# A change to a kernel

A Trainium2 kernel in raw Bass for eight cores. Each change is traced through the code before it is run; then its result is given, and at the end why.

## The inputs

From the reference program:

~~~python
kernel_name = 'mk_prb_d1_jaxref_2048_6b2b9b'
def setup_inputs(seed: int = 0):
    np.random.seed(seed)
    _w = jnp.asarray
    def _L0_attn_setup():
        import jax, jax.numpy as jnp
        import numpy as np
        B, S, DM = (2, 2048, 2048)
        H, KVH, HD = (16, 4, 128)
        REP = H // KVH
        ROPE_BASE = 10000.0
        EPS = 1e-06
        def _rope_tables(seq_len, dim):
            inv_freq = 1.0 / ROPE_BASE ** (jnp.arange(0, dim, 2, dtype=jnp.float32) / dim)
            t = jnp.arange(seq_len, dtype=jnp.float32)
            freqs = jnp.outer(t, inv_freq)
            emb = jnp.concatenate([freqs, freqs], -1)
            return (jnp.cos(emb), jnp.sin(emb))
        def _rotate_half(x):
            d = x.shape[-1] // 2
            return jnp.concatenate([-x[..., d:], x[..., :d]], axis=-1)
        key = jax.random.key(seed)
        k0, k1, k2, k3, k4 = jax.random.split(key, 5)
        w = lambda k, o, i: jax.random.normal(k, (o, i), jnp.float32) * (1.0 / np.sqrt(i))
        return {'x': jax.random.normal(k0, (B, S, DM), jnp.float32), 'Wq': w(k1, H * HD, DM), 'Wk': w(k2, KVH * HD, DM), 'Wv': w(k3, KVH * HD, DM), 'Wo': w(k4, DM, H * HD)}
    _L0_attn_in = _L0_attn_setup()
    def _L0_ffn_setup():
        import jax, jax.numpy as jnp
        import numpy as np
        E = 8
        TOP_K = 2
        H = 2048
        I = 1408
        SI = 5632
        key = jax.random.key(seed)
        ks = jax.random.split(key, 9)
        s = lambda fan_in: 1.0 / np.sqrt(fan_in)
        return {'hidden_states': jax.random.normal(ks[0], (4, 2048, H), dtype=jnp.float32), 'router_w': jax.random.normal(ks[1], (E, H), dtype=jnp.float32) * s(H), 'w_gate': jax.random.normal(ks[2], (E, H, I), dtype=jnp.float32) * s(H), 'w_up': jax.random.normal(ks[3], (E, H, I), dtype=jnp.float32) * s(H), 'w_down': jax.random.normal(ks[4], (E, I, H), dtype=jnp.float32) * s(I), 'sw_gate': jax.random.normal(ks[5], (H, SI), dtype=jnp.float32) * s(H), 'sw_up': jax.random.normal(ks[6], (H, SI), dtype=jnp.float32) * s(H), 'sw_down': jax.random.normal(ks[7], (SI, H), dtype=jnp.float32) * s(SI), 'shared_gate_w': jax.random.normal(ks[8], (H,), dtype=jnp.float32) * s(H)}
    _L0_ffn_in = _L0_ffn_setup()
    _d = {
        "L0_attn_x": _L0_attn_in["x"],
        "L0_attn_Wq": _L0_attn_in["Wq"],
        "L0_attn_Wk": _L0_attn_in["Wk"],
        "L0_attn_Wv": _L0_attn_in["Wv"],
        "L0_attn_Wo": _L0_attn_in["Wo"],
        "L0_ffn_router_w": _L0_ffn_in["router_w"],
        "L0_ffn_w_gate": _L0_ffn_in["w_gate"],
        "L0_ffn_w_up": _L0_ffn_in["w_up"],
        "L0_ffn_w_down": _L0_ffn_in["w_down"],
        "L0_ffn_sw_gate": _L0_ffn_in["sw_gate"],
        "L0_ffn_sw_up": _L0_ffn_in["sw_up"],
        "L0_ffn_sw_down": _L0_ffn_in["sw_down"],
        "L0_ffn_shared_gate_w": _L0_ffn_in["shared_gate_w"],
    }
    _x0 = _d["L0_attn_x"]
    _d["L0_attn_x"] = jax.random.normal(jax.random.fold_in(jax.random.key(seed), 1), (4, 2048, 2048), dtype=_x0.dtype)
    del _x0
    return _d
~~~

## The kernel

This version passes the check below. Parts that the changes do not touch are left out, as marked.

~~~python
import contextlib
import numpy as np
import concourse.bass as bass
import concourse.mybir as mybir
from concourse.bass_utils import run_bass_kernel_spmd
F32 = mybir.dt.float32
BF16 = mybir.dt.bfloat16
I32 = mybir.dt.int32
AF = mybir.ActivationFunctionType
ALU = mybir.AluOpType
AX = mybir.AxisListType
B, S, DM = 4, 2048, 2048
H, KVH, HD = 16, 4, 128
NT = 1024
TCH = NT // 128
ICH = DM // 128
NE, IFF, SI = 8, 1408, 5632
IFCH = IFF // 128
NUNIT = 12
LN_EPS = 1e-5
ATT_EPS = 1e-6
# ... lines 22 to 28 stand in the diff
    j = NFULL
    while True:
        worst = max([min(VM - 1, (2 * NT - VM * full) // (j - full + 1))
# ... lines 32 to 38 left out
VSIZE = visit_sizes()
NV = len(VSIZE)
VSUB = [(n + 127) // 128 for n in VSIZE]
# ... lines 42 to 44 left out
PIECE = 2048
# ... lines 46 to 49 left out
EARLY = 4
def make_schedule():
    visit = []
    for j in range(NV):
        steps = [("rx", 0, s) for s in range(VSUB[0])] if j == 0 else []
        steps += [("rg", j, i) for i in range(IFCH)]
        for ft in range(4):
            steps.append(("rd", j, ft))
            if j + 1 < NV and j + 1 != EARLY and ft < VSUB[j + 1]:
                steps.append(("rx", j + 1, ft))
# ... lines 60 to 66 stand in the diff
        first = 2 * oc
        q = oc - N_PK // 2
        cell = [("pj", first, 0)]
        more = min(first - 1 - rotated, 3) if q >= 2 else 0
        cell += [("rt", rotated + k, 0) for k in range(min(more, 2))]
        cell.append(("pj", first + 1, 0))
        cell += [("rt", rotated + k, 0) for k in range(2, more)]
        rotated += max(more, 0)
# ... lines 75 to 81 stand in the diff
    for c in range(TCH):
        k = TCH + c
        cells += [[("sc", c, 0)],
                  [("sc", c, 1), ("nu", c, 0), ("kt", k, 0)],
                  [("sc", c, 2), ("nu", c, 1), ("sm", k, 0)],
# ... lines 87 to 93 stand in the diff
        want = len(early) * max(n + 1 - ahead, 0) // (len(cells) - ahead)
        while given < want:
            order.append(early[given])
# ... lines 97 to 104 stand in the diff
    def cost(step):
        kind, a, _ = step
        if kind == "rx":
# ... lines 108 to 137 left out
SCHED = make_schedule()
def step_groups(step):
    kind, a, _ = step
# ... lines 141 to 143 left out
    kind, a, b = step
# ... lines 145 to 161 left out
    elif _k in ("rd", "sd"):
# ... lines 163 to 168 left out
def build_program():
# ... lines 170 to 183 left out
    d_cos = nc.dram_tensor("cosT", [128, NT], F32, kind="ExternalInput")
    d_sin = nc.dram_tensor("sinT", [128, NT], F32, kind="ExternalInput")
    d_cosp = nc.dram_tensor("cosTp", [128, NT], F32, kind="ExternalInput")
    d_sinp = nc.dram_tensor("sinTp", [128, NT], F32, kind="ExternalInput")
    d_mask = nc.dram_tensor("maskJI", [128, 128], F32, kind="ExternalInput")
    d_id32 = nc.dram_tensor("id32", [128, 128], F32, kind="ExternalInput")
    d_rmat = nc.dram_tensor("rmat", [128, 128], F32, kind="ExternalInput")
    d_tri = nc.dram_tensor("tri", [128, 128], F32, kind="ExternalInput")
# ... lines 192 to 198 stand in the diff
    XN = nc.alloc_sbuf_tensor("XN", [128, ICH * NT], BF16)
    A1 = nc.alloc_sbuf_tensor("A1", [128, max(IFCH * NT + IFCH * VM, H * NT)], BF16)
    KV = nc.alloc_sbuf_tensor("KV", [128, KVH * NT + TCH * KVH * 129], BF16)
    KV32 = KV.bitcast(F32)
    ST = nc.alloc_sbuf_tensor("ST", [128, 3 * 512 + 2 * KVH * 129], BF16)
    KTOK, STS, ZR = ST[:, 0:512], ST[:, 512:1024], ST[:, 1024:1536]
    ST32 = ST.bitcast(F32)
    STS0 = 768
    U = nc.alloc_sbuf_tensor("U", [128, 5632], F32)
    UB = U.bitcast(BF16)
    U32I = U.bitcast(I32)
    WA = nc.alloc_sbuf_tensor("WA", [128, 12288], BF16)
    WA32 = WA.bitcast(F32)
    GS = nc.alloc_sbuf_tensor("GS", [128, 2 * 512], F32)
    GSB = GS.bitcast(BF16)
    MASK = nc.alloc_sbuf_tensor("MASK", [128, 128], F32)
    ID32 = nc.alloc_sbuf_tensor("ID32", [128, 128], F32)
    IDB = nc.alloc_sbuf_tensor("IDB", [128, 128], BF16)
    RMAT = nc.alloc_sbuf_tensor("RMAT", [128, 128], BF16)
    PMASK = nc.alloc_sbuf_tensor("PMASK", [128, 1], F32)
    RT32 = nc.alloc_sbuf_tensor("RT32", [128, ICH * (NE + 1)], F32)
# ... lines 220 to 225 stand in the diff
    RC = nc.alloc_sbuf_tensor("RC", [128, N_CONST], F32)
# ... lines 227 to 233 stand in the diff
    TRASH = nc.alloc_sbuf_tensor("TRASH", [128, 2048], BF16)
# ... lines 235 to 248 stand in the diff
    def vt(lo, hi):
        return KV[:, KVH * NT + lo:KVH * NT + hi]
    HR0 = IFCH * NT
    IDX0 = 5120
    def xg(j, lo, hi):
        return OAB[:, lo:hi] if j < EARLY else KV[:, lo:hi]
    def hr(j, lo, hi):
# ... lines 256 to 270 stand in the diff
    REC = GS[:, 512:1024]
    def yrow(k):
        return (KV32[:, 0:2048], KV32[:, 2048:4096], A1_32[:, HR0 // 2:HR0 // 2 + 2048], YST[:, :])[k]
# ... lines 274 to 283 left out
    def heads(g, c):
        return bass.AP(A1, 4 * g * NT + c * 128, [[A1.shape[1], 128], [NT, 4], [1, 128]])
    def g3(t, col):
# ... lines 287 to 296 stand in the diff
    PAIRS = [[2, 3], [5, 6]]
    WO_BANK = [2, 3, 5, 6]
    WO_CT = [5, 6, 7, 0, 1, 2, 3, 4]
    st = contextlib.ExitStack()
    with st:
        def sem(name):
            return st.enter_context(nc.semaphore(name))
        s_c32, s_cbf = sem("c32_loaded"), sem("cbf_loaded")
# ... lines 305 to 316 stand in the diff
        s_pev, s_rot, s_rotev = sem("proj_evicted"), sem("rot_mm"), sem("rot_evicted")
        s_sin, s_rmin, s_rexp, s_rfin = sem("rope_sin"), sem("rope_min"), sem("rope_exp"), sem("rope_done")
        s_vev = sem("v_evicted")
        s_ktp, s_ktev = sem("k_transposed"), sem("k_tok_evicted")
        s_smm, s_sacc = sem("state_mm"), sem("state_added")
        s_stcp = sem("state_copied")
# ... lines 323 to 332 stand in the diff
        s_xrow = [sem("x_row%d_loaded" % i) for i in range(2)]
        s_xe, s_rsil, s_rh, s_yev = sem("x_evicted"), sem("r_silu_done"), sem("r_h_done"), sem("y_evicted")
        s_yst = [sem("y_store%d_done" % i) for i in range(4)]
        s_yg, s_cb = [sem("y_gather%d_done" % i) for i in range(4)], sem("combined")
# ... lines 337 to 373 stand in the diff
                if before(n, "pj"):
# ... lines 375 to 386 stand in the diff
                w = piece(p if i % 2 == 0 else p - 1)
                for ic in range(ICH):
                    ins = t.matmul(PS[2 + i % 2][:, :], w[:, ic * 128:(ic + 1) * 128],
                                   src[:, ic * NT + tt * 512:ic * NT + tt * 512 + 512],
                                   start=(ic == 0), stop=(ic == ICH - 1))
                ins.then_inc(s_grp, 1)
            def rotate(i):
                t.wait_ge(s_pev, i + 1)
                if i:
                    t.wait_ge(s_rotev, i)
                t.matmul(PS[5][:, :], RMAT[:, :], rope_item(i)[3], start=True, stop=True).then_inc(s_rot, 1)
            def v_project(n, ph, ct):
                src = XN if ph else A1
# ... lines 400 to 406 left out
                for ic in range(ICH):
                    ins = t.matmul(PS[2 + ct % 2][:, :], src[:, ic * NT + ct * 128:ic * NT + ct * 128 + 128],
# ... lines 409 to 411 left out
            def rank():
# ... lines 413 to 417 left out
                for k in range(TCH):
                    ins = t.matmul(PS[6][:, TCH * NE:TCH * NE + NE], ONES[:, :], MSK[:, k * NE:(k + 1) * NE],
                                   start=(k == 0), stop=(k == TCH - 1))
                ins.then_inc(s_rank, 1)
            def turn_k(n, k):
# ... lines 423 to 428 left out
                for g in range(KVH):
                    ins = t.transpose(PT[:, g * 128:(g + 1) * 128], kf(g * NT + c * 128, g * NT + c * 128 + 128),
                                      IDB[:, :])
                ins.then_inc(s_ktp, 1)
            def state(k, half):
# ... lines 434 to 441 left out
                for g in (2 * half, 2 * half + 1):
                    ins = t.matmul(PS[6][:, (g % 2) * 129:(g % 2 + 1) * 129], KTOK[:, g * 128:(g + 1) * 128],
# ... lines 444 to 497 left out
            def routed_gate_up(j, i, n, p):
# ... lines 499 to 507 left out
                for ic in range(ICH):
                    ins = t.matmul(bank[:, 0:nt], piece(p)[:, ic * 128:(ic + 1) * 128],
# ... lines 510 to 514 left out
                bank = PS[RBANK[(2 * k + 1) % 3]]
                for ic in range(ICH):
                    ins = t.matmul(bank[:, 0:nt], piece(p + 1)[:, ic * 128:(ic + 1) * 128],
                                   xg(j, ic * VM, ic * VM + nt), start=(ic == 0), stop=(ic == ICH - 1))
                ins.then_inc(s_grp, 1)
            def routed_down(j, ft, n, p):
# ... lines 521 to 523 left out
                for sub in range(VSUB[j]):
# ... lines 525 to 527 left out
                    for i in range(IFCH):
                        ins = t.matmul(PS[RBANK[dq % 3]][:, :], hr(j, i * VM + sub * 128, i * VM + sub * 128 + 128),
# ... lines 530 to 532 left out
            def shared_gate_up(u, i, n, p):
# ... lines 534 to 538 left out
                for tt in range(2):
# ... lines 540 to 542 left out
                    for half in range(2):
                        if tt == 0:
                            loaded(p + half)
                        for ic in range(ICH):
                            ins = t.matmul(PS[PAIRS[k % 2][half]][:, :], piece(p + half)[:, ic * 128:(ic + 1) * 128],
                                           XN[:, ic * NT + tt * 512:ic * NT + tt * 512 + 512],
                                           start=(ic == 0), stop=(ic == ICH - 1))
                        ins.then_inc(s_grp, 1)
            def shared_down(u, ft, n, p):
# ... lines 552 to 555 left out
                for ctg in range(4):
# ... lines 557 to 559 left out
                    for i in range(IFCH):
                        for k in range(2):
                            ct = 2 * ctg + k
                            ins = t.matmul(PS[PAIRS[q % 2][k]][:, :],
                                           A1[:, i * NT + ct * 128:i * NT + ct * 128 + 128],
# ... lines 565 to 571 stand in the diff
                p = PIECE0[n]
                if kind == "pj":
# ... lines 574 to 601 left out
        def prog_vector(v):
            v.memset(bass.AP(KV, KVH * NT + 128, [[KV.shape[1], 128], [129, TCH * KVH], [1, 1]]), 1.0)
# ... lines 604 to 661 stand in the diff
                v.drain()
                v.reduce_max(T2[:, 16:24], g3(TOP, 192), axis=AX.X)
# ... lines 664 to 688 left out
            def assign_slots():
# ... lines 690 to 755 left out
                for lo, hi, step in ((0, 22, 22 * 128), (22, 30, 8 * 128), (30, 34, 4 * 128)):
                    ins = v.scalar_tensor_tensor(
                        bc(U32I, IDX0 + lo, 34, NV, 1, hi - lo), bc(GSR, R_EV, 1, NV, 0, hi - lo), float(step),
                        bc(RC, C_CT, 0, NV, 1, hi - lo), ALU.mult, ALU.add)
                ins.then_inc(s_route, 1)
            def rope(n):
                kind, oc, tt, d = rope_item(n)
                v.wait_ge(s_csm if kind != "pk" else s_csp, 32)
                v.wait_ge(s_pev, n + 1)
                if n:
# ... lines 766 to 772 stand in the diff
                v.drain()
                v.tensor_scalar(GSB[:, 512:1024], GSB[:, 0:512], 0.0, None, ALU.min).then_inc(s_rmin, 1)
# ... lines 775 to 778 left out
                if kind == "pk":
                    v.tensor_tensor(GSB[:, 0:512], GSB[:, 0:512], GSB[:, 512:1024], ALU.add)
                    v.drain()
# ... lines 782 to 791 stand in the diff
                    v.wait_ge(s_stcp, k - TCH + 1)
                o = ST32[:, STS0 + half * 258:STS0 + half * 258 + 258]
                v.drain()
                v.tensor_tensor(o, o, PS[6][:, 0:258], ALU.add).then_inc(s_sacc, 1)
            def mask(c, g):
# ... lines 797 to 801 left out
                v.tensor_tensor(am, bass.AP(PS[2], 0, [[PS[2].shape[1], 128], [128, 4], [1, 128]]),
                                bass.AP(MASK, 0, [[MASK.shape[1], 128], [0, 4], [1, 128]]), ALU.mult).then_inc(s_am, 1)
            def heads_out(c, g):
                q = KVH * c + g
                v.wait_ge(s_den, q + 1)
                v.tensor_tensor(heads(g, c), bass.AP(PS[3], 0, [[PS[3].shape[1], 128], [128, 4], [1, 128]]),
                                bass.AP(GS, 512, [[GS.shape[1], 128], [128, 4], [1, 128]]), ALU.mult).then_inc(s_oev, 1)
# ... lines 809 to 815 left out
            def routed_x(xs, j, sub, g):
                cols = min(128, VSIZE[j] - sub * 128)
                for hh in range(2):
                    v.wait_ge(s_grp, g + hh + 1)
                    dst = OAB if j < EARLY else KV
# ... lines 821 to 836 left out
            def shared_add(u, ft, g):
                v.wait_ge(s_sig, 1)
                v.drain()
                for ctg in range(4):
                    q = 4 * (4 * u + ft) + ctg
                    v.wait_ge(s_grp, g + ctg + 1)
                    for k in range(2):
                        ct = 2 * ctg + k
                        o = oa(ct, ft * 512, (ft + 1) * 512)
                        v.scalar_tensor_tensor(o, PS[PAIRS[q % 2][k]][:, :], SIG[:, ct:ct + 1], o,
                                               ALU.mult, ALU.add).then_inc(s_dev, 1)
            def combine(ct):
                for k in range(2):
# ... lines 850 to 852 left out
                    v.scalar_tensor_tensor(oa(ct), yrow(b), T2[:, 16 + 8 * k + ct:17 + 8 * k + ct], oa(ct),
                                           ALU.mult, ALU.add).then_inc(s_cb, 1)
            xs = 0
            for n, (kind, a, b) in enumerate(SCHED):
                g = GROUP0[n]
                if kind == "rk":
# ... lines 859 to 866 stand in the diff
                    mask(a, b)
                elif kind == "nu":
# ... lines 869 to 880 left out
                elif kind == "cb":
                    combine(a)
# ... lines 883 to 942 stand in the diff
                s.wait_ge(s_ktp, k + 1)
                if k:
                    s.wait_ge(s_smm, 2 * k)
                s.copy(KTOK, PT[:, 0:KVH * 128]).then_inc(s_ktev, 1)
            def copy_state(c):
                s.wait_ge(s_init, 1)
                s.wait_ge(s_sacc, 2 * (TCH + c))
                if c:
                    s.wait_ge(s_num, KVH * c)
# ... lines 952 to 954 left out
                s.copy(bass.AP(ST, 1024, [[ST.shape[1], 128], [128, KVH], [1, 128]]),
                       bass.AP(ST32, STS0 + 128, [[w, 128], [129, KVH], [0, 128]])).then_inc(s_stcp, 1)
# ... lines 957 to 982 left out
            def routed_y(j, ft, g):
                for sub in range(VSUB[j]):
                    dq = 4 * sum(VSUB[:j]) + ft * VSUB[j] + sub
                    s.wait_ge(s_grp, g + sub + 1)
                    if dq >= 4:
                        s.wait_ge(s_yst[dq % 4], 16 * (dq // 4))
                    s.copy(YST[:, (dq % 4) * 512:(dq % 4 + 1) * 512], PS[RBANK[dq % 3]][:, :]).then_inc(s_yev, 1)
# ... lines 990 to 994 left out
            for n, (kind, a, b) in enumerate(SCHED):
                g = GROUP0[n]
                if kind == "pj":
# ... lines 998 to 1003 stand in the diff
                    copy_state(a)
                elif kind == "nu":
# ... lines 1006 to 1013 left out
                    shared_silu(a, b, g)
        def prog_gpsimd(g):
# ... lines 1016 to 1053 stand in the diff
                g.indirect_dma_start(piece(n, width), None, src.ap(),
                                     bass.IndirectOffsetOnAxis(ap=U32I[:, col:col + 1], axis=0)
                                     ).then_inc(s_piece[n % NRING], 16)
            def load_piece(n, src, row, width=PIECE):
                slot_free(n)
                g.dma_start(piece(n, width), src[row * 128:(row + 1) * 128, :]).then_inc(s_piece[n % NRING], 16)
# ... lines 1060 to 1063 left out
            def gather_y(ct):
                if ct == 0:
                    g.wait_ge(s_grp, GROUP0[LAST_ROUTED + 1])
                    for k in range(4):
                        g.wait_ge(s_yst[k], 16 * ((4 * sum(VSUB) - k + 3) // 4))
# ... lines 1069 to 1105 left out
        def prog_sync(sy):
            sy.dma_start(MASK[:, :], d_mask.ap()).then_inc(s_c32, 16)
            sy.dma_start(ID32[:, :], d_id32.ap()).then_inc(s_c32, 16)
            sy.dma_start(PMASK[:, :], d_pmask.ap()).then_inc(s_c32, 16)
            sy.dma_start(RT32[:, :], d_rtT.ap()).then_inc(s_c32, 16)
            sy.dma_start(RC[:, :], d_const.ap()).then_inc(s_c32, 16)
            for ct in range(TCH):
                sy.dma_start(oa(ct), d_x[ct * 128:(ct + 1) * 128, :]).then_inc(s_xm[ct], 16)
            sy.wait_ge(s_zt, 1)
            for ct in range(TCH):
# ... lines 1116 to 1125 stand in the diff
            def load_x(xs):
                sy.dma_start(xrow(xs), d_xg[X_ROW[xs]:X_ROW[xs] + 128, :]).then_inc(s_xrow[xs % 2], 16)
            def store_y(j, ft):
                for sub in range(VSUB[j]):
# ... lines 1130 to 1133 left out
                    sy.wait_ge(s_yev, dq + 1)
                    sy.dma_start(d_y[row:row + 128, ft * 512:(ft + 1) * 512],
                                 YST[:, (dq % 4) * 512:(dq % 4 + 1) * 512]).then_inc(s_yst[dq % 4], 16)
            def store_out(ft):
                for ct in range(TCH):
                    if ft == 0:
                        sy.wait_ge(s_cb, 2 * ct + 2)
# ... lines 1141 to 1162 stand in the diff
                        load_x(xs + 2)
                    xs += 1
                elif kind == "rd":
# ... lines 1166 to 1168 left out
            sy.wait_ge(s_out, 16 * 4 * TCH)
# ... lines 1170 to 1187 left out
def make_in_maps(inputs):
# ... lines 1189 to 1192 left out
    wo = np.asarray(inputs["L0_attn_Wo"], dtype=np.float32)
# ... lines 1194 to 1243 left out
        hh = core % 2
# ... lines 1245 to 1266 left out
        hh = core % 2
        out[b, hh * NT:(hh + 1) * NT, :] = res.results[core]["out"]
    return out
~~~

## The check

Each version is built for the chip and then run in the instruction-level simulator with its race detector on. The run must end, and the outputs must be finite and agree with the reference within bounds. A version can fail by a data race, a semaphore race, a deadlock, NaN or inf, wrong values, a read of memory that it has not written, or a refusal by the build. The simulator fills memory that was never written with NaN and refuses most reads of bytes that still belong to an earlier tile.

## Change 1, to the kernel above

~~~diff
--- before.py
+++ after.py
@@ -22,7 +22,7 @@
 ROPE_BASE = 10000.0
 N_PK, N_Q, N_K = 2 * KVH, 2 * H, 2 * KVH
 N_ITEM = N_PK + N_Q + N_K
-VM = 384
+VM = 512
 NFULL = 2 * NT // VM
 def visit_sizes():
     sizes = [VM] * NFULL
@@ -60,7 +60,8 @@
         visit.append(steps)
     early = [s for j in range(EARLY) for s in visit[j]]
     routed = [s for j in range(EARLY, NV) for s in visit[j]]
-    order = [("pj", n, 0) for n in range(N_PK)] + [("rk", 0, 0)] + [("vp", 0, ct) for ct in range(TCH)]
+    order = [("pj", n, 0) for n in range(N_PK)] + [("vp", 0, ct) for ct in range(TCH)]
+    order.insert(N_PK // 2, ("rk", 0, 0))
     cells = []
     rotated = 0
     for oc in range(N_PK // 2, N_ITEM // 2):
@@ -75,7 +76,7 @@
         if rotated >= N_PK and q >= 6 and q - 6 < TCH:
             c = q - 6
             cell = [("kt", c, 0)] + cell[:1] + [("sm", c, 0)] + cell[1:] + [("sm", c, 1)]
-        if q == 3:
+        if q == 1:
             cell.append(("sx", 0, 0))
         cells.append(cell)
     cells.append([("vp", 1, ct) for ct in range(TCH)] + [("rt", n, 0) for n in range(rotated, N_ITEM)] + [("cp", 0, 0)])
@@ -87,7 +88,7 @@
                   [("sc", c, 3), ("nu", c, 2), ("sm", k, 1)],
                   [("nu", c, 3)] + ([("cp", c + 1, 0)] if c + 1 < TCH else [])]
     cells = [[s for s in cell if not (s[0] in ("kt", "sm") and s[1] == 2 * TCH - 1)] for cell in cells]
-    ahead = 5
+    ahead = 4
     given = 0
     for n, cell in enumerate(cells):
         order += cell
@@ -97,8 +98,10 @@
             given += 1
     order += early[given:]
     order.append(("xl", 0, 0))
-    order += [("rx", EARLY, s) for s in range(VSUB[EARLY])]
-    order += [("wo", fq, 0) for fq in range(4)]
+    for fq in range(4):
+        order.append(("wo", fq, 0))
+        if fq == 0:
+            order += [("rx", EARLY, s) for s in range(VSUB[EARLY])]
     shared = []
     for u in range(NU):
         shared += [("sg", u, i) for i in range(IFCH)] + [("sd", u, ft) for ft in range(4)]
@@ -192,7 +195,6 @@
     d_const = nc.dram_tensor("route_const", [128, N_CONST], F32, kind="ExternalInput")
     d_pmask = nc.dram_tensor("pmask", [128, 1], F32, kind="ExternalInput")
     d_out = nc.dram_tensor("out", [NT, DM], F32, kind="ExternalOutput")
-    d_xn = nc.dram_tensor("xn_rows", [NT, DM], BF16, kind="Internal")
     d_xg = nc.dram_tensor("x_slots", [NSLOT, DM], BF16, kind="Internal")
     d_y = nc.dram_tensor("y_slots", [NSLOT, DM], F32, kind="Internal")
     OA = nc.alloc_sbuf_tensor("OA", [128, TCH * DM], F32)
@@ -220,6 +222,7 @@
     EPS = nc.alloc_sbuf_tensor("EPS", [128, 1], F32)
     YST = nc.alloc_sbuf_tensor("YST", [128, 4 * 512], F32)
     YSTB = YST.bitcast(BF16)
+    EPS2 = nc.alloc_sbuf_tensor("EPS2", [128, 1], F32)
     GSR = nc.alloc_sbuf_tensor("GSR", [128, 2 * VM], F32)
     TRI = nc.alloc_sbuf_tensor("TRI", [128, 128], BF16)
     ONES = nc.alloc_sbuf_tensor("ONES", [128, 128], BF16)
@@ -227,7 +230,8 @@
     MSK = nc.alloc_sbuf_tensor("MSK", [128, TCH * NE], BF16)
     SLOT = nc.alloc_sbuf_tensor("SLOT", [128, 2 * TCH], I32)
     SIG = nc.alloc_sbuf_tensor("SIG", [128, TCH], F32)
-    STAT = nc.alloc_sbuf_tensor("STAT", [128, 16 * 8], F32)
+    STAT = nc.alloc_sbuf_tensor("STAT", [128, 16 * 4], F32)
+    BNS = nc.alloc_sbuf_tensor("BNS", [128, 2 * 24], F32)
     T2 = nc.alloc_sbuf_tensor("T2", [128, 32], F32)
     LG = nc.alloc_sbuf_tensor("LG", [128, TCH * NE], F32)
     TOP = nc.alloc_sbuf_tensor("TOP", [128, 256], F32)
@@ -235,14 +239,17 @@
     OAB = OA.bitcast(BF16)
     PS = [nc.alloc_psum_tensor("ps%d" % i, [128, 512], F32) for i in range(7)]
     PT = nc.alloc_psum_tensor("pt", [128, 1024], BF16)
+    PT2 = PS[6].bitcast(BF16)
     def oa(ct, lo=0, hi=DM):
         return OA[:, ct * DM + lo:ct * DM + hi]
     def xslot(k):
         return WA32[:, (k % 3) * 2048:(k % 3 + 1) * 2048]
-    def uslot(k, lo=0, hi=2048):
+    def tslot(k, lo=0, hi=2048):
         return U[:, (k % 2) * 2048 + lo:(k % 2) * 2048 + hi]
-    def lnT(t, ct, q):
-        return bass.AP(t, (q * 4) * NT + ct * 128, [[t.shape[1], 128], [NT, 4], [1, 128]])
+    def pslot(k):
+        return KV[:, (k % 2) * 2048:(k % 2 + 1) * 2048]
+    def lnT(t, ct, ic, n):
+        return bass.AP(t, ic * NT + ct * 128, [[t.shape[1], 128], [NT, n], [1, 128]])
     A1_32 = A1.bitcast(F32)
     def kf(lo, hi):
         return KV[:, lo:hi]
@@ -256,15 +263,15 @@
         return OAB[:, 8192 + lo:8192 + hi] if j < EARLY else A1[:, HR0 + lo:HR0 + hi]
     def piece(n, width=PIECE):
         k = n % NRING
-        return WA[:, k * PIECE:k * PIECE + width] if k < 6 else UB[:, (k - 6) * PIECE:(k - 6) * PIECE + width]
+        if k < 6:
+            return WA[:, k * PIECE:k * PIECE + width]
+        u = (4, 0, 1, 2, 3)[k - 6]
+        return UB[:, u * PIECE:u * PIECE + width]
     N_EARLY_X = sum(VSUB[:EARLY])
     def xrow(n):
         if n < N_EARLY_X:
             return OAB[:, 13824 + 2048 * (n % 2):13824 + 2048 * (n % 2 + 1)]
         return TRASH[:, :] if n % 2 == 0 else ST[:, 0:2048]
-    def stage(ct):
-        lo = 20480 + 2048 * ct if ct < 6 else 2048 * (ct - 6)
-        return OAB[:, lo:lo + 2048]
     def cossin(kind, lo, hi):
         return TRASH[:, lo:hi] if kind == "pk" else OAB[:, 18432 + lo:18432 + hi]
     AMB = [GSB[:, 0:512], GSB[:, 512:1024]]
@@ -287,10 +294,6 @@
         return bass.AP(t, col, [[t.shape[1], 128], [NE, TCH], [1, NE]])
     def gbc(t, col):
         return bass.AP(t, col, [[t.shape[1], 128], [1, TCH], [0, NE]])
-    def ev_v(qc, main, q):
-        return 6 * qc + (3 + q if main else 1 + q // 2)
-    def ev_a(qc, main, q):
-        return 6 * qc + (3 + q if main else 1 + q // 2)
     def bc(t, col, s1, n1, s2, n2):
         return bass.AP(t, col, [[t.shape[1], 128], [s1, n1], [s2, n2]])
     RBANK = [0, 1, 4]
@@ -305,12 +308,10 @@
         s_xm = [sem("x_main%d_loaded" % i) for i in range(TCH)]
         s_xp = [sem("x_prefix_slot%d_loaded" % i) for i in range(3)]
         s_init = sem("state_zeroed")
-        s_sum_a, s_sq = sem("act_sums"), sem("act_squares")
-        s_sum_v, s_var = sem("dve_sums"), sem("variances")
-        s_rstd = sem("rstds")
-        s_xn = sem("normalized")
-        s_tp = sem("ln_transposed")
-        s_ev_v, s_ev_a = sem("ln_evicted_dve"), sem("ln_evicted_act")
+        s_var, s_rstd = sem("variances"), sem("rstds")
+        s_xnp, s_xnm = sem("prefix_normalized"), sem("main_normalized")
+        s_tpp, s_tpm = sem("prefix_transposed"), sem("main_transposed")
+        s_ev_p, s_ev_v, s_ev_a = sem("prefix_evicted"), sem("main_evicted_dve"), sem("main_evicted_act")
         s_rmm, s_lg = sem("router_mm"), sem("logits_kept")
         s_d2, s_e2, s_cmb = sem("top2_diff"), sem("top2_exp"), sem("combine_ready")
         s_csp, s_csm = sem("rope_prefix_loaded"), sem("rope_main_loaded")
@@ -323,10 +324,9 @@
         s_sc, s_am = sem("scores_mm"), sem("scores_masked")
         s_num, s_ln, s_den, s_oev = sem("num_den_mm"), sem("den_read"), sem("den_ready"), sem("heads_out")
         s_woev, s_sig = sem("wo_added"), sem("gate_sigmoid")
-        s_xd = [sem("xn_rows%d_stored" % i) for i in range(2)]
         s_zt, s_zero = sem("zeros_ready"), sem("x_slots_zeroed")
         s_route, s_rank = sem("slots_ready"), sem("rank_mm")
-        s_stg, s_scat = [sem("xn_staged%d" % i) for i in range(TCH)], sem("xn_scattered")
+        s_scat, s_scat4 = sem("xn_scattered"), sem("xn_scattered4")
         s_piece = [sem("piece%d_loaded" % i) for i in range(NRING)]
         s_grp = sem("ffn_groups_mm")
         s_sil, s_h, s_dev = sem("silu_done"), sem("h_done"), sem("down_added")
@@ -337,37 +337,41 @@
         s_out = sem("stored")
         def prog_tensor(t):
             t.wait_ge(s_c32, 80)
-            for qc in range(TCH):
-                for main in (0, 1):
-                    t.wait_ge(s_xn, 2 * qc + main + 1)
-                    src = uslot(qc) if main else xslot(qc)
-                    for q in range(4):
-                        if q >= 2:
-                            if main or q == 2:
-                                t.wait_ge(s_ev_v, ev_v(qc, main, q - 2))
-                            if main or q == 3:
-                                t.wait_ge(s_ev_a, ev_a(qc, main, q - 2))
-                        elif main:
-                            if q == 0:
-                                t.wait_ge(s_ev_v, ev_v(qc, 0, 2))
-                            else:
-                                t.wait_ge(s_ev_a, ev_a(qc, 0, 3))
-                        elif qc:
-                            t.wait_ge(s_ev_v, ev_v(qc - 1, 1, q + 2))
-                            t.wait_ge(s_ev_a, ev_a(qc - 1, 1, q + 2))
-                        for k in range(4):
-                            ic = q * 4 + k
-                            ins = t.transpose(PS[q % 2][:, k * 128:(k + 1) * 128],
-                                              src[:, ic * 128:(ic + 1) * 128], ID32[:, :])
-                        ins.then_inc(s_tp, 1)
-                t.wait_ge(s_ev_v, ev_v(qc, 1, 3))
-                t.wait_ge(s_ev_a, ev_a(qc, 1, 3))
-                if qc:
-                    t.wait_ge(s_lg, qc)
+            def turn_prefix(q):
+                t.wait_ge(s_xnp, q + 1)
+                for hh in range(2):
+                    if q:
+                        t.wait_ge(s_ev_p, 2 * (q - 1) + hh + 1)
+                    bank = PT if hh == 0 else PT2
+                    for k in range(8):
+                        ic = hh * 8 + k
+                        ins = t.transpose(bank[:, k * 128:(k + 1) * 128], pslot(q)[:, ic * 128:(ic + 1) * 128],
+                                          IDB[:, :])
+                    ins.then_inc(s_tpp, 1)
+            def turn_main(q):
+                t.wait_ge(s_xnm, q + 1)
+                for r in range(4):
+                    if q:
+                        t.wait_ge(s_ev_a, 4 * (q - 1) + r + 1)
+                    for k in range(4):
+                        ic = 4 * r + k
+                        ins = t.transpose(PS[r][:, k * 128:(k + 1) * 128], oa(q, ic * 128, (ic + 1) * 128), ID32[:, :])
+                    ins.then_inc(s_tpm, 1)
+            def route(q):
+                t.wait_ge(s_ev_a, 4 * q + 4)
+                if q:
+                    t.wait_ge(s_lg, q)
                 for ic in range(ICH):
-                    ins = t.matmul(PS[4][:, 0:NE + 1], uslot(qc + 1, ic * 128, (ic + 1) * 128),
+                    ins = t.matmul(PS[4][:, 0:NE + 1], tslot(q, ic * 128, (ic + 1) * 128),
                                    RT32[:, ic * (NE + 1):(ic + 1) * (NE + 1)], start=(ic == 0), stop=(ic == ICH - 1))
                 ins.then_inc(s_rmm, 1)
+            t.wait_ge(s_cbf, 48)
+            for q in range(TCH):
+                turn_prefix(q)
+                turn_main(q)
+                if q:
+                    route(q - 1)
+            route(TCH - 1)
             def loaded(n):
                 t.wait_ge(s_piece[n % NRING], 16 * (n // NRING + 1))
             def banks_free(n):
@@ -375,12 +379,16 @@
                     t.wait_ge(s_pev, before(n, "pj"))
                 if before(n, "vp"):
                     t.wait_ge(s_vev, before(n, "vp"))
+                if n == 0:
+                    t.wait_ge(s_ev_v, TCH)
+                    t.wait_ge(s_ev_a, 4 * TCH)
+                    t.wait_ge(s_ev_p, 2 * TCH)
             def project(n, i, p):
                 kind, _, tt, _ = rope_item(i)
                 src = A1 if kind == "pk" else XN
                 if i % 2 == 0:
                     loaded(p)
-                if SCHED[n - 1][0] == "vp":
+                if n == 0 or SCHED[n - 1][0] == "vp":
                     banks_free(n)
                 elif i >= 2:
                     t.wait_ge(s_pev, i - 1)
@@ -565,7 +573,6 @@
                                            piece(p + i // 4)[:, (i % 4) * 512:(i % 4 + 1) * 512],
                                            start=(i == 0), stop=(i == IFCH - 1))
                     ins.then_inc(s_grp, 1)
-            t.wait_ge(s_cbf, 48)
             t.wait_ge(s_lg, TCH)
             xs = 0
             for n, (kind, a, b) in enumerate(SCHED):
@@ -604,58 +611,43 @@
             v.memset(ONES[:, :], 1.0)
             v.memset(YST[:, :], 0.0).then_inc(s_zt, 1)
             v.memset(EPS[:, :], ATT_EPS)
+            v.memset(EPS2[:, :], LN_EPS)
             v.memset(ST32[:, STS0:STS0 + KVH * 129], 0.0).then_inc(s_init, 1)
-            def variance(idx):
-                s0 = idx * 8
-                v.tensor_scalar(STAT[:, s0 + 2:s0 + 3], STAT[:, s0:s0 + 1], 1.0 / DM, None, ALU.mult)
-                v.tensor_scalar(STAT[:, s0 + 4:s0 + 5], STAT[:, s0 + 1:s0 + 2], 1.0 / DM, None, ALU.mult)
-                v.drain()
-                v.tensor_tensor(STAT[:, s0 + 3:s0 + 4], STAT[:, s0 + 2:s0 + 3], STAT[:, s0 + 2:s0 + 3], ALU.mult)
-                v.drain()
-                v.tensor_tensor(STAT[:, s0 + 4:s0 + 5], STAT[:, s0 + 4:s0 + 5], STAT[:, s0 + 3:s0 + 4], ALU.subtract)
-                v.drain()
-                v.tensor_scalar(STAT[:, s0 + 4:s0 + 5], STAT[:, s0 + 4:s0 + 5], LN_EPS, None,
-                                ALU.add).then_inc(s_var, 1)
-            def normalize(qc, main):
-                s0 = ((TCH if main else 0) + qc) * 8
-                v.wait_ge(s_rstd, 2 * qc + main + 1)
-                if main and qc:
-                    v.wait_ge(s_rmm, qc)
-                src = oa(qc) if main else xslot(qc)
-                dst = uslot(qc) if main else xslot(qc)
-                v.tensor_scalar(dst, src, STAT[:, s0 + 2:s0 + 3], STAT[:, s0 + 6:s0 + 7],
-                                ALU.subtract, ALU.mult).then_inc(s_xn, 1)
-            for pc in range(TCH + 2):
-                if pc >= 2:
-                    qc = pc - 2
-                    normalize(qc, 0)
-                    for q in (0, 2):
-                        v.wait_ge(s_tp, 8 * qc + q + 1)
-                        v.tensor_copy(lnT(A1, qc, q), PS[q % 2][:, 0:512]).then_inc(s_ev_v, 1)
-                    normalize(qc, 1)
-                    for q in range(4):
-                        v.wait_ge(s_tp, 8 * qc + 4 + q + 1)
-                        if q % 2 == 0:
-                            v.tensor_copy(lnT(XN, qc, q), PS[q % 2][:, 0:512]).then_inc(s_ev_v, 1)
-                        else:
-                            if qc and q == 1:
-                                v.wait_ge(s_xd[(qc - 1) % 2], 16 * ((qc + 1) // 2))
-                            v.wait_ge(s_ev_a, ev_a(qc, 1, q))
-                            v.tensor_copy(uslot(qc + 1, q * 512, (q + 1) * 512),
-                                          PS[q % 2][:, 0:512]).then_inc(s_ev_v, 1)
-                    v.wait_ge(s_rmm, qc + 1)
-                    v.tensor_copy(SIG[:, qc:qc + 1], PS[4][:, NE:NE + 1])
-                    v.tensor_copy(LG[:, qc * NE:(qc + 1) * NE], PS[4][:, 0:NE]).then_inc(s_lg, 1)
-                if pc < TCH:
-                    v.wait_ge(s_xm[pc], 16)
-                    v.reduce_sum(STAT[:, (TCH + pc) * 8:(TCH + pc) * 8 + 1], oa(pc), axis=AX.X).then_inc(s_sum_v, 1)
-                if 1 <= pc <= TCH:
-                    v.wait_ge(s_sq, 2 * pc - 1)
-                    v.wait_ge(s_sum_a, pc)
-                    variance(pc - 1)
-                    v.wait_ge(s_sq, 2 * pc)
-                    v.drain()
-                    variance(TCH + pc - 1)
+            def logits(q):
+                v.wait_ge(s_rmm, q + 1)
+                v.tensor_copy(SIG[:, q:q + 1], PS[4][:, NE:NE + 1])
+                v.tensor_copy(LG[:, q * NE:(q + 1) * NE], PS[4][:, 0:NE]).then_inc(s_lg, 1)
+            def statistics(q, main):
+                k = 2 * q + main
+                v.wait_ge(s_xm[q] if main else s_xp[q % 3], 16 if main else 16 * (q // 3 + 1))
+                src = oa(q) if main else xslot(q)
+                b0 = main * 24
+                for r in range(4):
+                    v.bn_stats(BNS[:, b0 + 6 * r:b0 + 6 * r + 6], src[:, r * 512:(r + 1) * 512])
+                v.drain()
+                v.bn_aggr(STAT[:, 4 * k:4 * k + 2], BNS[:, b0:b0 + 24]).then_inc(s_var, 1)
+            def normalize(q, main):
+                k = 2 * q + main
+                v.wait_ge(s_rstd, k + 1)
+                if not main and q >= 2:
+                    v.wait_ge(s_tpp, 2 * (q - 1))
+                v.drain()
+                v.tensor_scalar(oa(q) if main else pslot(q), oa(q) if main else xslot(q),
+                                STAT[:, 4 * k:4 * k + 1], STAT[:, 4 * k + 3:4 * k + 4],
+                                ALU.subtract, ALU.mult).then_inc(s_xnm if main else s_xnp, 1)
+            for it in range(TCH + 2):
+                for main in (0, 1):
+                    if it < TCH:
+                        statistics(it, main)
+                    if 1 <= it <= TCH:
+                        normalize(it - 1, main)
+                if it >= 2:
+                    q = it - 2
+                    v.wait_ge(s_ev_a, 4 * q + 4)
+                    v.tensor_copy(lnT(XN, q, 0, ICH), tslot(q)).then_inc(s_ev_v, 1)
+                if it >= 3:
+                    logits(it - 3)
+            logits(TCH - 1)
             EQ1, EQ2, L2, T1 = TOP[:, 0:64], TOP[:, 64:128], TOP[:, 128:192], TOP[:, 192:256]
             def first_of(eq, eq_col):
                 v.tensor_tensor(T1, eq, bc(RC, C_E8, 0, TCH, 1, NE), ALU.mult)
@@ -766,7 +758,7 @@
                     v.wait_ge(s_rfin, n)
                 v.tensor_tensor(GSB[:, 0:512], d, cossin(kind, tt * 512, tt * 512 + 512), ALU.mult)
                 v.wait_ge(s_rotev, n + 1)
-                v.tensor_tensor(GSB[:, 512:1024], GSB[:, 1024:1536],
+                v.tensor_tensor(GSB[:, 512:1024], GSB[:, 1024 + 512 * (n % 2):1536 + 512 * (n % 2)],
                                 cossin(kind, NT + tt * 512, NT + tt * 512 + 512), ALU.mult).then_inc(s_sin, 1)
                 v.drain()
                 v.tensor_tensor(GSB[:, 0:512], GSB[:, 0:512], GSB[:, 512:1024], ALU.add)
@@ -782,10 +774,6 @@
                     v.tensor_scalar(d, GSB[:, 0:512], PMASK[:, 0:1], None, ALU.mult).then_inc(s_rfin, 1)
                 else:
                     v.tensor_tensor(d, GSB[:, 0:512], GSB[:, 512:1024], ALU.add).then_inc(s_rfin, 1)
-            def v_evict(ct, g):
-                v.wait_ge(s_grp, g + 1)
-                v.tensor_copy(bass.AP(KV, KVH * NT + ct * KVH * 129, [[KV.shape[1], 128], [129, KVH], [1, 128]]),
-                              PS[2 + ct % 2][:, :]).then_inc(s_vev, 1)
             def state_add(k, half):
                 v.wait_ge(s_smm, 2 * k + half + 1)
                 if k >= TCH:
@@ -859,8 +847,6 @@
                     assign_slots()
                 elif kind == "rt":
                     rope(a)
-                elif kind == "vp":
-                    v_evict(b, g)
                 elif kind == "sm":
                     state_add(a, b)
                 elif kind == "sc":
@@ -883,60 +869,50 @@
         def prog_scalar(s):
             def load_prefix(pc):
                 if pc >= 3:
-                    s.wait_ge(s_tp, 8 * (pc - 3) + 4)
+                    s.wait_ge(s_xnp, pc - 2)
                 s.dma_start(xslot(pc), d_xp[pc * 128:(pc + 1) * 128, :]).then_inc(s_xp[pc % 3], 16)
-            def rstd(idx, k):
-                s0 = idx * 8
+            def rstd(k):
                 s.wait_ge(s_var, k + 1)
-                s.activation(STAT[:, s0 + 7:s0 + 8], STAT[:, s0 + 4:s0 + 5], AF.Ln)
+                s.activation(STAT[:, 4 * k + 2:4 * k + 3], STAT[:, 4 * k + 1:4 * k + 2], AF.Ln, bias=EPS2[:, 0:1])
                 s.drain()
-                s.activation(STAT[:, s0 + 6:s0 + 7], STAT[:, s0 + 7:s0 + 8], AF.Exp,
+                s.activation(STAT[:, 4 * k + 3:4 * k + 4], STAT[:, 4 * k + 2:4 * k + 3], AF.Exp,
                              scale=-0.5).then_inc(s_rstd, 1)
-            load_prefix(0)
-            load_prefix(1)
-            for pc in range(TCH + 2):
-                if pc >= 2:
-                    qc = pc - 2
-                    for q in (1, 3):
-                        s.wait_ge(s_tp, 8 * qc + q + 1)
-                        s.copy(lnT(A1, qc, q), PS[q % 2][:, 0:512]).then_inc(s_ev_a, 1)
-                    for q in range(4):
-                        s.wait_ge(s_tp, 8 * qc + 4 + q + 1)
-                        if q % 2 == 0:
-                            if qc and q == 0:
-                                s.wait_ge(s_xd[(qc - 1) % 2], 16 * ((qc + 1) // 2))
-                            s.wait_ge(s_ev_v, ev_v(qc, 1, q))
-                            s.copy(uslot(qc + 1, q * 512, (q + 1) * 512), PS[q % 2][:, 0:512]).then_inc(s_ev_a, 1)
-                        else:
-                            s.copy(lnT(XN, qc, q), PS[q % 2][:, 0:512]).then_inc(s_ev_a, 1)
-                if 1 <= pc and pc + 1 < TCH:
-                    load_prefix(pc + 1)
-                if pc < TCH:
-                    s.wait_ge(s_xp[pc % 3], 16 * (pc // 3 + 1))
-                    s.drain()
-                    s.activation(TRASH[:, :], xslot(pc), AF.Copy,
-                                 accum_out=STAT[:, pc * 8:pc * 8 + 1]).then_inc(s_sum_a, 1)
-                    s.drain()
-                    s.activation(TRASH[:, :], xslot(pc), AF.Square,
-                                 accum_out=STAT[:, pc * 8 + 1:pc * 8 + 2]).then_inc(s_sq, 1)
-                    s.drain()
-                    s.wait_ge(s_xm[pc], 16)
-                    s0 = (TCH + pc) * 8
-                    s.activation(TRASH[:, :], oa(pc), AF.Square,
-                                 accum_out=STAT[:, s0 + 1:s0 + 2]).then_inc(s_sq, 1)
-                if 1 <= pc <= TCH:
-                    rstd(pc - 1, 2 * (pc - 1))
-                    rstd(TCH + pc - 1, 2 * (pc - 1) + 1)
+            for pc in range(3):
+                load_prefix(pc)
+            s.wait_ge(s_init, 1)
+            for it in range(TCH + 2):
+                if it < TCH:
+                    rstd(2 * it)
+                    rstd(2 * it + 1)
+                if 3 <= it + 1 < TCH:
+                    load_prefix(it + 1)
+                if 1 <= it <= TCH:
+                    q = it - 1
+                    for hh in range(2):
+                        s.wait_ge(s_tpp, 2 * q + hh + 1)
+                        s.copy(lnT(A1, q, 8 * hh, 8), (PT if hh == 0 else PT2)[:, :]).then_inc(s_ev_p, 1)
+                if it >= 2:
+                    q = it - 2
+                    for r in range(4):
+                        if r == 0 and q >= 2:
+                            s.wait_ge(s_rmm, q - 1)
+                            s.wait_ge(s_ev_v, q - 1)
+                        s.wait_ge(s_tpm, 4 * q + r + 1)
+                        s.copy(tslot(q, r * 512, (r + 1) * 512), PS[r][:, :]).then_inc(s_ev_a, 1)
             s.wait_ge(s_d2, 1)
             s.activation(T2[:, 24:32], T2[:, 16:24], AF.Exp).then_inc(s_e2, 1)
             def evict(i, g):
                 s.wait_ge(s_grp, g + 1)
                 s.copy(rope_item(i)[3], PS[2 + i % 2][:, :]).then_inc(s_pev, 1)
+            def v_evict(ct, g):
+                s.wait_ge(s_grp, g + 1)
+                s.copy(bass.AP(KV, KVH * NT + ct * KVH * 129, [[KV.shape[1], 128], [129, KVH], [1, 128]]),
+                       PS[2 + ct % 2][:, :]).then_inc(s_vev, 1)
             def rope(n):
                 s.wait_ge(s_rot, n + 1)
-                if n:
-                    s.wait_ge(s_sin, n)
-                s.copy(GSB[:, 1024:1536], PS[5][:, :]).then_inc(s_rotev, 1)
+                if n >= 2:
+                    s.wait_ge(s_sin, n - 1)
+                s.copy(GSB[:, 1024 + 512 * (n % 2):1536 + 512 * (n % 2)], PS[5][:, :]).then_inc(s_rotev, 1)
                 s.wait_ge(s_rmin, n + 1)
                 s.activation(GSB[:, 512:1024], GSB[:, 512:1024], AF.Exp).then_inc(s_rexp, 1)
             def k_tok(k):
@@ -998,6 +974,8 @@
                     evict(a, g)
                 elif kind == "rt":
                     rope(a)
+                elif kind == "vp":
+                    v_evict(b, g)
                 elif kind == "kt":
                     k_tok(a)
                 elif kind == "cp":
@@ -1016,38 +994,28 @@
             g.dma_start(IDB[:, :], d_id32.ap()).then_inc(s_cbf, 16)
             g.dma_start(RMAT[:, :], d_rmat.ap()).then_inc(s_cbf, 16)
             g.dma_start(TRI[:, :], d_tri.ap()).then_inc(s_cbf, 16)
-            def store_rows(qc):
-                g.wait_ge(s_xn, 2 * qc + 2)
-                g.dma_start(d_xn[qc * 128:(qc + 1) * 128, :], uslot(qc)).then_inc(s_xd[qc % 2], 16)
-            for qc in range(5):
-                store_rows(qc)
-            g.wait_ge(s_sq, 2 * TCH)
             g.dma_start(TRASH[:, 0:NT], d_cosp.ap()).then_inc(s_csp, 16)
             g.dma_start(TRASH[:, NT:2 * NT], d_sinp.ap()).then_inc(s_csp, 16)
-            for qc in range(5, TCH - 1):
-                store_rows(qc)
             def scatter():
-                g.dma_start(cossin("q", 0, NT), d_cos.ap()).then_inc(s_csm, 16)
-                g.dma_start(cossin("q", NT, 2 * NT), d_sin.ap()).then_inc(s_csm, 16)
                 g.wait_ge(s_route, 1)
                 g.wait_ge(s_zero, 16)
-                for ct in range(TCH):
-                    g.wait_ge(s_stg[ct], 16)
+                g.wait_ge(s_xnm, TCH)
+                for ct in (4, 5, 6, 7, 0, 1, 2, 3):
                     for k in range(2):
                         g.indirect_dma_start(
                             d_xg.ap(), bass.IndirectOffsetOnAxis(ap=SLOT[:, 8 * k + ct:8 * k + ct + 1], axis=0),
-                            stage(ct), None).then_inc(s_scat, 16)
+                            oa(ct), None).then_inc(s_scat4 if ct == 4 else s_scat, 16)
+                g.wait_ge(s_scat4, 32)
+                g.dma_start(cossin("q", 0, NT), d_cos.ap()).then_inc(s_csm, 16)
+                g.dma_start(cossin("q", NT, 2 * NT), d_sin.ap()).then_inc(s_csm, 16)
             def slot_free(n):
                 if n >= NRING:
                     g.wait_ge(s_grp, PIECE_READ[n - NRING])
                 elif n < 6:
-                    g.wait_ge(s_tp, 8 * (TCH - 1) + 4)
-                else:
-                    if n == 6:
-                        store_rows(TCH - 1)
+                    g.wait_ge(s_xnp, TCH)
+                elif n > 6:
                     g.wait_ge(s_rmm, TCH)
-                    for k in range(2):
-                        g.wait_ge(s_xd[k], 16 * TCH // 2)
+                    g.wait_ge(s_ev_v, TCH)
             def gather_piece(n, src, j, c, width=PIECE):
                 slot_free(n)
                 col = IDX0 + j * 34 + c
@@ -1116,10 +1084,6 @@
                 sy.wait_ge(s_xm[ct], 16)
             sy.dma_start(d_xg.ap().rearrange("(k p) f -> p k f", p=128),
                          bass.AP(YSTB, 0, [[YSTB.shape[1], 128], [0, NSLOT // 128], [1, DM]])).then_inc(s_zero, 16)
-            sy.wait_ge(s_xn, 2 * TCH)
-            for ct in range(TCH):
-                sy.wait_ge(s_xd[ct % 2], 16 * (ct // 2 + 1))
-                sy.dma_start(stage(ct), d_xn[ct * 128:(ct + 1) * 128, :]).then_inc(s_stg[ct], 16)
             def reload_x(ct):
                 sy.dma_start(oa(ct), d_x[ct * 128:(ct + 1) * 128, :]).then_inc(s_xm[ct], 16)
             X_ROW = [VROW[j] + 128 * k for j in range(NV) for k in range(VSUB[j])]
@@ -1141,22 +1105,24 @@
                     sy.wait_ge(s_dev, 8 * (4 * (NU - 1) + ft) + ct + 1)
                     sy.dma_start(d_out[ct * 128:(ct + 1) * 128, ft * 512:(ft + 1) * 512],
                                  oa(ct, ft * 512, (ft + 1) * 512)).then_inc(s_out, 16)
-            sy.wait_ge(s_scat, 32 * TCH)
+            sy.wait_ge(s_scat4, 32)
+            sy.wait_ge(s_scat, 32 * (TCH - 1))
+            load_x(0)
+            load_x(1)
+            sy.wait_ge(s_tpm, 4 * TCH)
             for ct in WO_CT[0:3]:
                 reload_x(ct)
-            load_x(0)
-            load_x(1)
             xs = 0
             for n, (kind, a, b) in enumerate(SCHED):
                 if kind == "xl":
                     sy.wait_ge(s_grp, GROUP0[n])
                     sy.wait_ge(s_rfin, N_ITEM)
-                    for ct in WO_CT[3:]:
-                        reload_x(ct)
                     sy.wait_ge(s_oev, KVH * TCH)
                     sy.wait_ge(s_sacc, 2 * (2 * TCH - 1))
                     load_x(xs)
                     load_x(xs + 1)
+                    for ct in WO_CT[3:]:
+                        reload_x(ct)
                 elif kind == "rx":
                     if xs + 2 < (len(X_ROW) if xs >= N_EARLY_X else N_EARLY_X):
                         sy.wait_ge(s_grp, GROUP0[n] + 2)
~~~

### Trace

**Step 1. Hunks in order.**
- `VM` 384→512: sizes A1, GSR, `xg`, `hr`, the visit list.
- Schedule: `rk` moves in after four `pj`; `sx` from q 3 to q 1; `ahead` 5→4; `rx` of visit EARLY moves behind `wo` 0.
- `d_xn` goes; EPS2 and BNS come; STAT shrinks; PT2 is a BF16 view of PS[6].
- `tslot` in U, `pslot` in KV; `piece` 6..10 permuted; `stage` goes.
- The preamble is rewritten on PE, DVE and ACT with `bn_stats`, new semaphores and an in-place main normalisation.
- `rope` alternates GSB 1024 and 1536; `v_evict` moves from DVE to ACT.
- The scatter reads `oa(ct)`; cos/sin load after `s_scat4`; sync loads and reloads are reordered.

**Step 2. Preamble progress: can the engines block one another?**
At DVE trip `it`: `statistics(it,0)`, `normalize(it-1,0)`, `statistics(it,1)`, `normalize(it-1,1)`, then the wait `s_ev_a` ≥ 4(it-2)+4. ACT trip `it` needs `s_var` 2it+2, which DVE gives before that wait.
- it=0: ACT does rstd 0 and 1.
- it=1: DVE normalises 0, PE turns it, ACT copies prefix 0.
- it=4: ACT main copy q=2 waits `s_rmm` 1 and `s_ev_v` 1. Route(0) follows `turn_main(1)` and needs `s_ev_a` 4, given in trip 2; DVE copy 0 also sits in trip 2.
- it=9: q=7 needs `s_rmm` 6 and `s_ev_v` 6. Route(5) is at PE q=6 and needs `s_lg` 5, given by `logits(4)` in DVE trip 7.
- Route(7) needs `s_lg` 7, given by `logits(6)` in trip 9.

No cycle.

**Step 3. Preamble buffers.**
- `load_prefix(3)` waits `s_xnp` 1, so slot 0 has been read.
- `pslot(q)` for q≥2 waits `s_tpp` 2(q-1), both halves of q-2.
- PT and PT2 are reused under `s_ev_p` 2(q-1)+hh+1; PS[r] under `s_ev_a`; PS[4] under `s_lg`.
- `tslot(q)` is reused after `s_rmm` and `s_ev_v` ≥ q-1, meaning trips 0..q-2 are done.
- STAT ends at 4·15+3=63 of 64. BNS holds 48.
- `v.drain()` stands before `bn_aggr` and before each normalisation, as the Trainium skill's VectorE page asks for a same-engine dependency through a small statistic; ACT has `s.drain()` between Ln and Exp.
- EPS2 is set before the memset that raises `s_init`, which ACT waits for.
- IDB is covered by `s_cbf` 48.

**Step 4. Freed space and pieces.**
WA pieces wait `s_xnp` 8, after the last xslot read. Piece 6 maps to u=4, U columns 4096..5120, outside both `tslot` areas (0..4096). Pieces 7..10 wait `s_rmm` 8 and `s_ev_v` 8. IDX0=5120 starts where u=4 ends. At `n == 0`, `banks_free` waits for every eviction, PT2 included, so PS[6] is clear before rank.

**Step 5. OA after normalisation.**
Scatter waits `s_route`, which comes after all logits and therefore all transposes, and `s_xnm` 8. Cos/sin fill OAB 18432..20480, FP32 9216..10240, inside `oa(4)`; `s_scat4` 32 covers both reads of it. Sync waits 32 plus 224 for all sixteen scatters before `load_x(0)`. The reload of 5, 6, 7 follows. Issuing the FP32-to-BF16 cast from GPSIMD agrees with the skill's DMA page. At `xl`, `s_grp` and `s_rfin` precede the reload of 0..4. No unordered access is printed.

**Step 6. Schedule, rope, eviction.**
Rank precedes `sx`, so `s_route` can be met. `v_evict` still waits for its matmul group; the ones columns lie at offset 128 of each 129 and are disjoint. Rope slot n%2 waits `s_sin` n-1, so item n-2 was consumed; 2048 BF16 columns is exactly GSB. Other users of GSB 1536..2048 in left-out lines cannot be checked.

**Step 7. Space.**
The allocations, all printed, in bytes per partition: OA 65536, XN 32768, A1 33792, KV 16448, ST 5136, U 22528, WA 24576, GS 4096, YST 8192, GSR 4096, TRASH 4096. These give 221264. MASK, ID32, IDB, RMAT, PMASK, RT32 and EPS add 2120; TRI through TOP add 2592 with BNS; EPS2 adds 4: 225980, plus RC.
The earlier version had 223988 plus its RC, already above the usual 208 KiB, so this build does not hold that reserve. Against 229376 there remain 3396 bytes for RC, padding and whatever reserve this build keeps. N_CONST is left out; the named fields are small. Not a finding.

**Step 8. Does VM=512 fit the visit buffers?**
`xg` early: 16·512=8192, ending where `hr` early starts. `hr` early: 8192+11·512=13824, where `xrow` starts. KV: 8192 of 8224. PSUM groups of at most 512 columns fit a bank. A1 is max(11264+5632, 16384)=16896, and late `hr` ends at 16896. Nothing runs out of bounds.

**Step 9. Is every late `hr` byte written before it is read?**
`routed_down` reads `hr(j, i * VM + sub * 128, i * VM + sub * 128 + 128)`, always 128 columns, for each sub of `VSUB[j]`, while gate and up compute only `bank[:, 0:nt]`.
NFULL is now 2048//512=4, so visit 4 is the first sized by `min(VM - 1, (2 * NT - VM * full) // (j - full + 1))`. With full=0 this is 2048//5=409; full=1 gives 384. The size is at most 511 before whatever lines 32 to 38 do. `cols = min(128, VSIZE[j] - sub * 128)` and the rounding-up in VSUB show that sizes need not be multiples of 128.
With 409, VSUB is 4, and for i=10, sub=3 the read is A1 columns 11264+5120+384=16768 to 16896. Written columns stop at 16384+409=16793.

**Step 10. Can stale data fill the tail?**
Under VM=384 late `hr` ended at 11264+4224=15488, inside the H·NT=16384 columns that the heads fill, so the ragged tail was always initialised. Now columns 16384..16896 lie beyond the heads, beyond A1's prefix rows (16·1024=16384) and beyond the shared area (11264). The printed memsets touch KV, ONES, YST, EPS, EPS2 and ST32, not A1. Visits 0..3 use OAB for `hr`, so visit 4 is the first writer there, and later visits cannot help it. With 409, columns 16793..16896 are therefore unwritten when `routed_down(4, …)` loads them as the stationary operand.
The gated product's write width is in left-out lines; a full-width write or a size rounded to 512 would remove this. The NaN values reach only padding rows of the bank, which the token gather need not select, yet the read itself is one of the check's failures.

**Step 11. Forecast.**
Preamble ordering, OA reuse and progress all close. The one fault found is the read of A1's new tail in visit 4, which no printed line initialises and which does not depend on timing. It is forecast to show as a read of never-written memory, with NaN on the way as the nearby form. The doubt is in the unseen rounding and write width.

Verdict before the run: it reads memory that it has not written, or goes out of bounds (chance of passing: 36 in 100).

### Result

The version read memory that it had not written, or went out of bounds.

~~~text
RuntimeError: Attempt to read data for sbuf tensor A1 (id: 8) accessed memory that's partially uninitialized
~~~

## Trying a fix

Steps 9 and 10 found this fault. The message names A1 and says partially uninitialized, which fits the 128-column stationary read crossing column 16793 if visit 4 likely holds 409 tokens. A repair can initialise columns 16384 to 16896 before visit 4; one early memset covers every visit size.

~~~diff
--- before.py
+++ after.py
@@ -613,4 +613,5 @@
             v.memset(EPS[:, :], ATT_EPS)
             v.memset(EPS2[:, :], LN_EPS)
+            v.memset(A1[:, H * NT:HR0 + IFCH * VM], 0.0)
             v.memset(ST32[:, STS0:STS0 + KVH * 129], 0.0).then_inc(s_init, 1)
             def logits(q):
~~~

The zeros cover exactly the columns that neither the heads nor the prefix rows fill, and they stay finite in the padding rows. The memset stands early on the Vector queue, with many drains before the gated product, so ordering looks sound. No space or count changes. The risk is a second fault in the later visits, the combine step or the moved reloads, which the stopped run could not reach. Chance of passing: 77 in 100.

The patched version passed the check.

The pass confirms that the missing values lay in the tail and that the message hid no second failure. The patch cures the fault, costs one small early memset and adds no wait; it was not run on a chip. Another place is the 128-column slice in `routed_down`. The forecast's "the moved reloads, which the stopped run could not reach" is false: `xl` and `wo` stand before visit 4 in the printed order. The 409 rests on left-out lines, as "likely" admits.

## Why change 1 failed

The rule that decides the case comes from the check: every byte of a matmul's operands must be written before it is read, padding included. At `VM = 384` late `hr` ended inside the columns that the prefix transposes and heads had filled, so the same full-width read met stale but finite padding. Since a matmul computes `lhsT.T @ rhs`, a padding column reaches only its own output row, which the gather by slot index should not select. So the checker alone objects, as far as the printed lines show, and the zeros of the patch meet its rule without changing a value that the gather should select.

The trace in hindsight. The forecast before the first run was right. Steps 9 and 10 decided it: the full 128-column read, the ragged width `nt` and a tail that no printed line fills.

Step 7 is false in one number: "The earlier version had 223988 plus its RC". From 225980, taking away 1024 for A1, 1024 for GSR, 192 for BNS and 4 for EPS2, and adding 256 for STAT, gives 223992. Nothing followed from it. Step 3 also says that the Trainium skill's VectorE page asks for the `v.drain()`: for a stale same-engine read that page names a semaphore, one intervening Vector instruction or strict ordering as the remedy. Nothing followed from that either.

The 409 in step 9 rests on the left-out rest of `visit_sizes`, and step 10 says openly that the write width is unseen. The repair, which fills just that tail and passes, settles that doubt: the tail was read with part of it unwritten. The patched version's pass shows that the preamble ordering holds in the simulator and that the allocations fit.

To carry over. When a tile-size constant grows and a shared buffer's size is a `max` of several uses, compute which columns only the grown use reaches, and check that a full-width read of a ragged tile there has a writer for its padding.
